# A change to a kernel

A Trainium2 kernel in Tile. Each change is traced through the code before it is run; then its result is given, and at the end why.

## The inputs

From the reference program:

~~~python
kernel_name = 'mk_cond_resid_d2_seqx_r4_52c477'
_drawn_inputs = setup_inputs
def setup_inputs(seed: int=0):
    np.random.seed(seed)
    _w = jnp.asarray
    def _rec_inputs():
        import jax
        import jax.numpy as jnp
        _rk = jax.random.key(seed)
        x = -0.000125 + 0.9999 * jax.random.normal(jax.random.fold_in(_rk, 1), (8, 256, 1024), jnp.float32)
        _lenS = 256 - jax.random.randint(jax.random.fold_in(_rk, 7), (8,), 0, max(1, 256 // 4) + 1, jnp.int32)
        _lenS2 = 256 - jax.random.randint(jax.random.fold_in(_rk, 8), (8,), 0, max(1, 256 // 4) + 1, jnp.int32)
        itok_B_0_7 = jax.random.randint(jax.random.fold_in(_rk, 11), (8,), 0, 8, jnp.int32)
        itok_B_0_15 = jax.random.randint(jax.random.fold_in(_rk, 12), (8,), 0, 16, jnp.int32)
        return (x, itok_B_0_7, itok_B_0_15)
    x, itok_B_0_7, itok_B_0_15 = _rec_inputs()
    def _L0_cond_setup():
        import jax, jax.numpy as jnp
        import numpy as np
        TOP_K = 2
        LANG_BIAS = 5.0
        SCALING = 32.0 / 16.0
        LANGUAGE_PAD_ID = -1
        key = jax.random.key(seed)
        ks = jax.random.split(key, 6)
        B, T, D, O, E, R = (4, 512, 1024, 1024, 8, 16)
        x = jax.random.normal(ks[0], (B, T, D), dtype=jnp.float32)
        language_ids = jax.random.randint(ks[1], (B,), 0, E).astype(jnp.int64)
        W = jax.random.normal(ks[2], (O, D), dtype=jnp.float32) * (1.0 / np.sqrt(D))
        Wr = jax.random.normal(ks[3], (E, D), dtype=jnp.float32) * (1.0 / np.sqrt(D))
        A = jax.random.normal(ks[4], (E, R, D), dtype=jnp.float32) * (1.0 / np.sqrt(D))
        Bm = jax.random.normal(ks[5], (O, R), dtype=jnp.float32) * 0.0
        Bm = jnp.broadcast_to(Bm, (E, O, R)) + jax.random.normal(ks[5], (E, O, R), dtype=jnp.float32) * 0.02
        return {'x': x, 'language_ids': language_ids, 'W': W, 'Wr': Wr, 'A': A, 'B': Bm}
    _L0_cond_all = _L0_cond_setup()
    _L0_cond_in = {k: v for k, v in _L0_cond_all.items() if k in ('W', 'Wr', 'A', 'B')}
    del _L0_cond_all
    def _L1_cond_setup():
        import jax, jax.numpy as jnp
        import numpy as np
        MAX_LORAS = 16
        IN, OUT = (1024, 1024)
        B, S = (8, 512)
        key = jax.random.key(seed)
        k1, k2, k3 = jax.random.split(key, 3)
        x = jax.random.normal(k1, (B, S, IN), dtype=jnp.float32)
        adapter_ids = jax.random.randint(k2, (B,), 0, MAX_LORAS)
        weight = jax.random.normal(k3, (MAX_LORAS, OUT, IN), dtype=jnp.float32) * 0.02
        return {'x': x, 'adapter_ids': adapter_ids, 'weight': weight}
    _L1_cond_all = _L1_cond_setup()
    _L1_cond_in = {k: v for k, v in _L1_cond_all.items() if k in ('weight',)}
    del _L1_cond_all
    return {'x': x, 'itok_B_0_7': itok_B_0_7, 'itok_B_0_15': itok_B_0_15, 'L0_cond_W': _L0_cond_in['W'], 'L0_cond_Wr': _L0_cond_in['Wr'], 'L0_cond_A': _L0_cond_in['A'], 'L0_cond_B': _L0_cond_in['B'], 'L1_cond_weight': _L1_cond_in['weight']}
def setup_inputs(seed=0):
    import zlib
    import numpy as np
    out = dict(_drawn_inputs(seed))
    spreads = {}
    factors = {'L0_cond_Wr': 4.977}
    for name, (base, spread) in spreads.items():
        noise = np.random.default_rng([zlib.crc32(name.encode()), seed]).standard_normal(out[name].shape)
        drawn = base * np.exp(spread * noise) if base else spread * noise
        out[name] = jnp.asarray(drawn.astype(out[name].dtype))
    for name, factor in factors.items():
        out[name] = (out[name] * factor).astype(out[name].dtype)
    return out
~~~

## The kernel

This version passes the check below.

~~~python
from contextlib import ExitStack
import concourse.bass as bass
import concourse.tile as tile
from concourse import mybir
from concourse.bass import ts
from concourse.masks import make_identity
from concourse._compat import with_exitstack
F32 = mybir.dt.float32
I32 = mybir.dt.int32
AF = mybir.ActivationFunctionType
ALU = mybir.AluOpType
AX = mybir.AxisListType
PSUM = bass.MemoryType.PSUM
P = 128
NE = 8
LANG_BIAS = 5.0
SCALING = 2.0
NEG = -3.0e38
@with_exitstack
def kernel_body(
    ctx: ExitStack,
    tc: tile.TileContext,
    xT: bass.AP,
    lang: bass.AP,
    adapt: bass.AP,
    wT: bass.AP,
    wrT: bass.AP,
    aT: bass.AP,
    bT: bass.AP,
    w1: bass.AP,
    out: bass.AP,
):
    nc = tc.nc
    D = O = 1024
    ER = aT.shape[2]
    E = NE
    R = ER // E
    NB = lang.shape[1]
    NAD = w1.shape[0]
    S = 256
    KC = D // P
    KH = KC // 2
    TB = 512
    NH = 2
    TH = 2 * TB
    Q = TB // 2
    C = TH // P
    G = 4
    EP = P // G
    KG = KC // G
    SH = S // 2
    OG = O // 2
    GH = OG // 2
    NGRP = NB * 2
    const = ctx.enter_context(tc.tile_pool(name="const", bufs=1))
    slots_p = ctx.enter_context(tc.tile_pool(name="slots", bufs=1))
    sub = ctx.enter_context(tc.tile_pool(name="sub", bufs=2))
    upool = ctx.enter_context(tc.tile_pool(name="upool", bufs=1))
    zpool = ctx.enter_context(tc.tile_pool(name="zpool", bufs=4))
    rpool = ctx.enter_context(tc.tile_pool(name="rpool", bufs=1))
    ps_acc = ctx.enter_context(tc.tile_pool(name="ps_acc", bufs=6, space=PSUM))
    ps_r = ctx.enter_context(tc.tile_pool(name="ps_r", bufs=1, space=PSUM))
    slot = [slots_p.tile([P, KH, TB], F32, name=f"slot{i}") for i in range(17)]
    wslot = [
        {"11": 0, "12": 1, "21": 2, "22": 3, "s1": 4},
        {"11": 4, "12": 1, "21": 0, "22": 2, "s1": 3},
    ]
    xslot = [{"11": 9, "12": 10, "21": 11, "22": 12}, {"11": 5, "12": 6, "21": 7, "22": 8}]
    yslot = [{"11": 13, "12": 14, "21": 15, "22": 16}, {"11": 9, "12": 10, "21": 11, "22": 12}]
    u3slot = [12, 8]
    rawslot = [(3, 1), (4, 0), (2, 7)]
    tslot = [[(6, 0), (6, 1), (5, 0)], [(5, 1), (8, 0), (8, 1)]]
    def wblk(h, ij):
        return slot[wslot[h][ij]]
    def xblk(h, ij):
        return slot[xslot[h][ij]]
    def quarter(blk, i, j):
        return blk[:, 2 * i : 2 * i + 2, j * Q : (j + 1) * Q]
    def yq(h, ij):
        return slot[yslot[h][ij]].rearrange("p k (c n) -> p k c n", c=2).rearrange(
            "p k c n -> p (k c) n"
        ).rearrange("p (q m) n -> p q m n", q=4)
    a_sb = const.tile([P, KC, ER], F32, name="a_sb")
    wr_sb = const.tile([P, KC, EP], F32, name="wr_sb")
    b_sb = const.tile([ER, O], F32, name="b_sb")
    ids = const.tile([P, 2, NB], I32, name="ids")
    def load_xk(h, i, j, k):
        nc.sync.dma_start(xblk(h, f"{i+1}{j+1}")[:, k, :], xT[h, i, j, :, k, :])
    def load_x(h, i, j):
        nc.sync.dma_start(xblk(h, f"{i+1}{j+1}"), xT[h, i, j])
    def load_w(h, i, j):
        nc.sync.dma_start(wblk(h, f"{i+1}{j+1}"), wT[i, j])
    for i in range(2):
        for k in range(KH):
            nc.scalar.dma_start(a_sb[:, i * KH + k, :], aT[:, i * KH + k, :])
            load_xk(0, i, 0, k)
    nc.scalar.dma_start(wr_sb, wrT)
    nc.scalar.dma_start(ids[:, 0, :], lang.partition_broadcast(P))
    nc.scalar.dma_start(ids[:, 1, :], adapt.partition_broadcast(P))
    load_w(0, 0, 0)
    load_x(0, 0, 1)
    load_x(0, 1, 1)
    load_w(0, 0, 1)
    nc.scalar.dma_start(b_sb, bT)
    load_w(0, 1, 0)
    load_w(0, 1, 1)
    ident = const.tile([P, P], F32, name="ident")
    make_identity(nc, ident)
    desc_i = const.tile([P, E], I32, name="desc_i")
    nc.gpsimd.iota(desc_i, pattern=[[-1, E]], base=E, channel_multiplier=0)
    ecol_i = const.tile([P, E], I32, name="ecol_i")
    nc.gpsimd.iota(ecol_i, pattern=[[1, E]], base=0, channel_multiplier=0)
    desc = const.tile([P, E], F32, name="desc")
    nc.vector.tensor_copy(desc, desc_i)
    ecol = const.tile([P, E], F32, name="ecol")
    nc.vector.tensor_copy(ecol, ecol_i)
    sel = const.tile([P, E], F32, name="sel")
    nc.vector.tensor_tensor(sel, ident[:, :E], ident[:, EP : EP + E], ALU.add)
    for g in range(2, G):
        nc.vector.tensor_tensor(sel, sel, ident[:, g * EP : g * EP + E], ALU.add)
    ids_f = const.tile([P, 2, NB], F32, name="ids_f")
    bias = const.tile([P, NB, E], F32, name="bias")
    aid_i = const.tile([P, NB], I32, name="aid_i")
    def use_ids():
        nc.vector.tensor_copy(ids_f, ids)
        nc.vector.tensor_tensor(
            bias,
            ids_f[:, 0, :].unsqueeze(2).to_broadcast([P, NB, E]),
            ecol.unsqueeze(1).to_broadcast([P, NB, E]),
            ALU.is_equal,
        )
        nc.vector.tensor_scalar(bias, bias, LANG_BIAS, None, ALU.mult)
        wrap = const.tile([P, NB], F32, name="wrap")
        nc.vector.tensor_scalar(wrap, ids_f[:, 1, :], 0.0, float(NAD), ALU.is_lt, ALU.mult)
        nc.vector.tensor_tensor(wrap, ids_f[:, 1, :], wrap, ALU.add)
        nc.vector.tensor_scalar(aid_i, wrap, 0.0, float(NAD - 1), ALU.max, ALU.min)
    def tt(out_, x, y, op):
        nc.vector.tensor_tensor(out_, x, y, op)
    def add(out_, x, y):
        tt(out_, x, y, ALU.add)
    def minus(out_, x, y):
        tt(out_, x, y, ALU.subtract)
    def add_identity(blk, start=0):
        d = blk
        d = bass.AP(d.tensor, d.offset, [d.ap[0], [TB + P, KH], [1, P]])
        add(d, d, ident.unsqueeze(1).to_broadcast([P, KH, P]))
    hT, lgT, gate8, hg = {}, {}, {}, {}
    ps_t = {}
    def project(h, j):
        ps_h = ps_r.tile([ER, TB], F32, name=f"ps_h_{h}_{j}", tag="r1")
        for k in range(KC):
            nc.tensor.matmul(
                ps_h,
                lhsT=a_sb[:, k, :],
                rhs=xblk(h, f"{k // KH + 1}{j+1}")[:, k % KH, :],
                start=(k == 0),
                stop=(k == KC - 1),
            )
        hT[h, j] = rpool.tile([ER, TB], F32, name=f"hT_{h}_{j}", tag=f"hT{j}")
        nc.scalar.copy(hT[h, j], ps_h)
    def route(h, j):
        ps_l = ps_r.tile([P, TB], F32, name=f"ps_l_{h}_{j}", tag="r2")
        for i in range(KG):
            for g in range(G):
                k = i * G + g
                nc.tensor.matmul(
                    ps_l[ts(g, EP), :],
                    lhsT=wr_sb[:, k, :],
                    rhs=xblk(h, f"{k // KH + 1}{j+1}")[:, k % KH, :],
                    start=(i == 0),
                    stop=(i == KG - 1),
                )
        lgT[h, j] = rpool.tile([P, TB], F32, name=f"lgT_{h}_{j}", tag=f"lgT{j}")
        nc.scalar.copy(lgT[h, j], ps_l)
    def logits(h):
        ps = ps_r.tile([P, C, E], F32, name=f"ps_t_{h}", tag="r2")
        for c in range(C):
            j, r = divmod(c, TB // P)
            nc.tensor.matmul(
                ps[:, c, :], lhsT=lgT[h, j][:, ts(r, P)], rhs=sel, start=True, stop=True
            )
        lg = rpool.tile([P, C, E], F32, name=f"lg_{h}", tag="lg")
        nbh, per = NB // NH, S // P
        add(
            lg.rearrange("p (b c) e -> p b c e", b=nbh),
            ps.rearrange("p (b c) e -> p b c e", b=nbh),
            bias[:, h * nbh : (h + 1) * nbh, :].unsqueeze(2).to_broadcast([P, nbh, per, E]),
        )
        gate8[h] = lg
    def first_max(src, h, n):
        m = rpool.tile([P, C], F32, name=f"m{n}_{h}", tag=f"m{n}")
        place = rpool.tile([P, C, E], F32, name=f"place{n}_{h}", tag=f"place{n}")
        first = rpool.tile([P, C], F32, name=f"first{n}_{h}", tag=f"first{n}")
        hot = rpool.tile([P, C, E], F32, name=f"hot{n}_{h}", tag=f"hot{n}")
        wide = [P, C, E]
        return m, hot, [
            lambda: nc.vector.tensor_reduce(m, src, AX.X, ALU.max),
            lambda: tt(place, src, m.unsqueeze(2).to_broadcast(wide), ALU.is_equal),
            lambda: tt(place, place, desc.unsqueeze(1).to_broadcast(wide), ALU.mult),
            lambda: nc.vector.tensor_reduce(first, place, AX.X, ALU.max),
            lambda: tt(hot, place, first.unsqueeze(2).to_broadcast(wide), ALU.is_equal),
        ]
    def gating(h):
        lg = gate8[h]
        m1, hot1, ops1 = first_max(lg, h, 1)
        rest = rpool.tile([P, C, E], F32, name=f"rest_{h}", tag="rest")
        m2, hot2, ops2 = first_max(rest, h, 2)
        dm = rpool.tile([P, C], F32, name=f"dm_{h}", tag="dm")
        ex = rpool.tile([P, C], F32, name=f"ex_{h}", tag="ex")
        den = rpool.tile([P, C], F32, name=f"den_{h}", tag="den")
        g1 = rpool.tile([P, C], F32, name=f"g1_{h}", tag="g1")
        g2 = rpool.tile([P, C], F32, name=f"g2_{h}", tag="g2")
        wide = [P, C, E]
        gate8[h] = hot1
        return ops1 + [
            lambda: nc.vector.scalar_tensor_tensor(rest, hot1, NEG, lg, ALU.mult, ALU.add)
        ] + ops2 + [
            lambda: minus(dm, m2, m1),
            lambda: nc.scalar.activation(ex, dm, AF.Exp),
            lambda: nc.vector.tensor_scalar(den, ex, 1.0, None, ALU.add),
            lambda: nc.vector.reciprocal(g1, den),
            lambda: nc.vector.tensor_scalar(g1, g1, SCALING, None, ALU.mult),
            lambda: tt(g2, g1, ex, ALU.mult),
            lambda: tt(hot1, hot1, g1.unsqueeze(2).to_broadcast(wide), ALU.mult),
            lambda: tt(hot2, hot2, g2.unsqueeze(2).to_broadcast(wide), ALU.mult),
            lambda: add(hot1, hot1, hot2),
        ]
    def apply_gates(h):
        hg[h] = rpool.tile([ER, TH], F32, name=f"hg_{h}", tag="hg")
        n = C // 2
        for j in range(2):
            gates = rpool.tile([P, n * E, R], F32, name=f"gates_{h}_{j}", tag=f"lgT{j}")
            nc.vector.tensor_copy(
                gates,
                gate8[h][:, j * n : (j + 1) * n, :]
                .rearrange("p c e -> p (c e)")
                .unsqueeze(2)
                .to_broadcast([P, n * E, R]),
            )
            ps_g = ps_r.tile([ER, TB], F32, name=f"ps_g_{h}_{j}", tag=f"r{j+1}")
            flat = gates.rearrange("p ce r -> p (ce r)")
            for c in range(n):
                nc.tensor.transpose(ps_g[:, ts(c, P)], flat[:, ts(c, ER)], ident)
            tt(hg[h][:, ts(j, TB)], ps_g, hT[h, j], ALU.mult)
    bdiff = const.tile([ER, OG + 3 * Q], F32, name="bdiff")
    def b_differences():
        minus(bdiff[:, :OG], b_sb[:, :OG], b_sb[:, OG:])
        for n, x in enumerate((b_sb[:, :OG], b_sb[:, OG:], bdiff[:, :OG])):
            minus(bdiff[:, OG + n * Q : OG + (n + 1) * Q], x[:, :Q], x[:, Q:])
    def b_part(rows):
        x = (b_sb[:, :OG], b_sb[:, OG:], bdiff[:, :OG])[rows]
        return x[:, :Q], x[:, Q:], bdiff[:, OG + rows * Q : OG + (rows + 1) * Q]
    todo = []
    def pump(n=1):
        for _ in range(n):
            if todo:
                todo.pop(0)()
    def flush():
        pump(len(todo))
    def halves(fn, out_, x, y):
        return [
            lambda c=c: fn(out_[:, 2 * c : 2 * c + 2, :], x[:, 2 * c : 2 * c + 2, :], y[:, 2 * c : 2 * c + 2, :])
            for c in range(2)
        ]
    subs = {}
    def make_subs(key, wb, xb):
        a = lambda i, j: quarter(wb, j, i)
        b = lambda i, j: quarter(xb, i, j)
        t = {}
        def op(name, fn, x, y):
            def run():
                bufs = 2 if name in ("s1", "s2", "t1", "t2") else 1
                t[name] = sub.tile([P, 2, Q], F32, name=f"{name}_{key}", tag=name, bufs=bufs)
                fn(t[name], *(t[v] if isinstance(v, str) else v for v in (x, y)))
            return run
        subs[key] = (a, b, t)
        return [
            op("s1", add, a(1, 0), a(1, 1)),
            op("s2", minus, "s1", a(0, 0)),
            op("t1", minus, b(0, 1), b(0, 0)),
            op("t2", minus, b(1, 1), "t1"),
            op("s3", minus, a(0, 0), a(1, 0)),
            op("t3", minus, b(1, 1), b(0, 1)),
            op("t4", minus, b(1, 0), "t2"),
            op("s4", minus, a(0, 1), "s2"),
        ]
    def product(key, base, dest, lora=None, tokens=None):
        a, b, t = subs.pop(key)
        bank = {}
        if lora is not None:
            up0, up1, up_d = b_part(lora)
            tok = lambda c: tokens[:, c * Q : (c + 1) * Q]
        def mm(name, lhs, rhs, first=False, up=None, c=0):
            if first:
                bank[name] = ps_acc.tile([P, 2, Q], F32, name=f"{name}_{key}", tag="acc")
            for k in range(2):
                for m in range(2):
                    nc.tensor.matmul(
                        bank[name][:, m, :],
                        lhsT=lhs[:, k, ts(m, P)],
                        rhs=rhs[:, k, :],
                        start=(first and k == 0 and m == 0),
                        stop=(k == 1),
                        skip_group_check=True,
                    )
            if up is not None and lora is not None:
                for m in range(2):
                    nc.tensor.matmul(
                        bank[name][:, m, :],
                        lhsT=up[:, ts(m, P)],
                        rhs=tok(c),
                        start=False,
                        stop=True,
                        skip_group_check=True,
                    )
            return bank[name]
        if lora is None:
            up0 = up1 = up_d = None
        u2 = upool.tile([P, 2, Q], F32, name=f"u2_{key}", tag="u2")
        u3 = upool.tile([P, 2, Q], F32, name=f"u3_{key}", tag="u3")
        A = mm("A", a(0, 0), b(0, 0), True)
        p1 = upool.tile([P, 3, 2, Q], F32, name=f"p1_{key}", tag="p1")
        if base is None:
            nc.scalar.copy(p1[:, 0], A)
            pump()
            p12 = p21 = p22 = p1[:, 0]
        else:
            add(p1, A.unsqueeze(1).to_broadcast([P, 3, 2, Q]), base[:, 1:4])
            p12, p21, p22 = p1[:, 0], p1[:, 1], p1[:, 2]
        B = mm("B", t["s2"], t["t2"], True)
        add(u2, B, p12)
        pump()
        A = mm("A", a(0, 1), b(1, 0), False, up0, 0)
        if base is None:
            nc.scalar.copy(dest[:, 0], A)
            pump()
        else:
            add(dest[:, 0], A, base[:, 0])
        pump()
        B = mm("B", t["s3"], t["t3"])
        add(u3, B, p22)
        pump()
        Cb = mm("C", t["s1"], t["t1"], True, up1, 1)
        add(dest[:, 3], Cb, u3)
        pump()
        B = mm("B", a(1, 1), t["t4"], False, up1, 0)
        add(dest[:, 2], B, p21)
        pump()
        Cb = mm("C", t["s4"], b(1, 1), False, up_d, 1)
        add(dest[:, 1], Cb, u2)
        flush()
    raws, tws, sums = {}, {}, {}
    def load_w1(n):
        b, g = divmod(n, 2)
        raws[n] = [slot[i] for i in rawslot[n % 3]]
        v = nc.sync.value_load(aid_i[0:1, b : b + 1], min_val=0, max_val=NAD - 1)
        for i in range(2):
            nc.sync.dma_start(raws[n][i], w1[bass.ds(v, 1), g, i].rearrange("a p k n -> p (a k) n"))
    def block(n, i, j):
        return raws[n][i][:, :, j * GH : (j + 1) * GH]
    def prep_w1(n):
        g = n % 2
        tws[n] = [slot[i].rearrange("p k (u n) -> p (k u) n", u=2)[:, 4 * v : 4 * v + 4, :] for i, v in tslot[g]]
        return [
            lambda: add_identity(raws[n][g]),
            lambda: minus(tws[n][0], block(n, 1, 1), block(n, 0, 1)),
            lambda: minus(block(n, 0, 1), block(n, 0, 1), block(n, 0, 0)),
            lambda: minus(tws[n][1], block(n, 1, 1), block(n, 0, 1)),
            lambda: minus(tws[n][2], block(n, 1, 0), tws[n][1]),
        ]
    def yhalf(b):
        h, r = divmod(b, NB // NH)
        j, c = divmod(r, 2)
        def half(i, k):
            blk = yq(h, f"{k+1}{j+1}")
            v = blk.rearrange("p (r c) m n -> p r c m n", c=2)[:, :, c]
            return v[:, :, :, i * SH : (i + 1) * SH]
        return half
    def prep_y(b):
        half = yhalf(b)
        def tile_of(i):
            t = sub.tile([P, 2, 2, SH], F32, name=f"sy{i}_{b}", tag=("s1", "s2", "t1", "t2")[i], bufs=2)
            sums[b].append(t)
            return t
        def s1():
            sums[b] = []
            add(tile_of(0), half(1, 0), half(1, 1))
        return [
            s1,
            lambda: minus(tile_of(1), sums[b][0], half(0, 0)),
            lambda: minus(tile_of(2), half(0, 0), half(1, 0)),
            lambda: minus(tile_of(3), half(0, 1), sums[b][1]),
        ]
    def adapter_group(n):
        b, g = divmod(n, 2)
        half = yhalf(b)
        s1, s2, s3, s4 = sums[b]
        t3, t2, t4n = tws.pop(n)
        t1 = block(n, 0, 1)
        bank = {}
        def mm(name, lhs, rhs, first=False):
            if first:
                bank[name] = ps_acc.tile([P, TB], F32, name=f"{name}1_{n}", tag="acc")
            for k in range(KH):
                nc.tensor.matmul(
                    bank[name][:, :GH],
                    lhsT=lhs[:, k // 2, k % 2, :],
                    rhs=rhs[:, k, :],
                    start=(first and k == 0),
                    stop=(k == KH - 1),
                    skip_group_check=True,
                )
            return bank[name][:, :GH]
        z = [zpool.tile([P, OG], F32, name=f"z_{n}_{i}", tag="z") for i in range(2)]
        p1 = upool.tile([P, GH], F32, name=f"q1_{n}", tag="p1")
        u2 = upool.tile([P, GH], F32, name=f"q2_{n}", tag="u2")
        u3 = upool.tile([P, GH], F32, name=f"q3_{n}", tag="u3")
        nc.scalar.copy(p1, mm("A", half(0, 0), block(n, 0, 0), True))
        pump()
        add(u2, mm("B", s2, t2, True), p1)
        pump()
        nc.scalar.copy(z[0][:, :GH], mm("A", half(0, 1), block(n, 1, 0)))
        pump()
        add(u3, mm("B", s3, t3), p1)
        pump()
        add(z[1][:, GH:], mm("C", s1, t1, True), u3)
        pump()
        add(z[1][:, :GH], mm("B", half(1, 1), t4n), p1)
        pump()
        add(z[0][:, GH:], mm("C", s4, block(n, 1, 1)), u2)
        flush()
        for i in (1, 0):
            r = b * S + i * SH
            nc.sync.dma_start(out[r : r + SH, ts(g, OG)], z[i])
        if n + 3 < NGRP:
            load_w1(n + 3)
    ctx.enter_context(tc.manual_schedule())
    w0 = lambda ij: wblk(0, ij)
    add_identity(w0("11"))
    for f in make_subs("0_1", w0("11"), xblk(0, "11")):
        f()
    use_ids()
    b_differences()
    add_identity(w0("22"))
    project(0, 0)
    route(0, 0)
    project(0, 1)
    route(0, 1)
    for h in range(NH):
        W = lambda ij, h=h: wblk(h, ij)
        X = lambda ij, h=h: xblk(h, ij)
        y11, y12, y21, y22 = (yq(h, ij) for ij in ("11", "12", "21", "22"))
        u3 = slot[u3slot[h]].rearrange("p k (c n) -> p (k c) n", c=2).rearrange(
            "p (q m) n -> p q m n", q=4
        )
        if h == 0:
            logits(0)
            todo += gating(0)
        todo += make_subs(f"{h}_2", W("12"), X("21"))
        todo += halves(add, W("s1"), W("21"), W("22"))
        product(f"{h}_1", None, y21)
        if h == 0:
            apply_gates(0)
            for i in range(2):
                for j in range(2):
                    load_x(1, i, j)
        todo += halves(minus, X("12"), X("12"), X("11"))
        todo += halves(minus, W("11"), W("s1"), W("11"))
        todo += make_subs(f"{h}_5", W("s1"), X("12"))
        tok = hg[h][:, :TB], hg[h][:, TB:]
        product(f"{h}_2", y21, y11, 0, tok[0])
        todo += halves(minus, W("12"), W("12"), W("11"))
        todo += make_subs(f"{h}_3", W("12"), X("22"))
        product(f"{h}_5", None, y22, 1, tok[1])
        if h == 0:
            load_w(1, 0, 0)
        todo += halves(minus, X("12"), X("22"), X("12"))
        todo += halves(minus, X("11"), X("12"), X("11"))
        todo += make_subs(f"{h}_6", W("11"), X("12"))
        product(f"{h}_3", None, y12, 2, tok[1])
        if h == 0:
            load_w(1, 0, 1)
            project(1, 0)
            route(1, 0)
        else:
            load_w1(0)
        todo += halves(minus, X("21"), X("21"), X("12"))
        todo += halves(minus, W("21"), W("22"), W("11"))
        todo += make_subs(f"{h}_7", W("21"), X("11"))
        y12b, y21b, y22b = (slot[yslot[h][ij]] for ij in ("12", "21", "22"))
        todo += halves(add, y12b, y12b, y22b)
        product(f"{h}_6", y21, y21)
        if h == 0:
            load_w(1, 1, 0)
            project(1, 1)
            route(1, 1)
        todo += make_subs(f"{h}_4", W("22"), X("21"))
        todo += halves(add, y12b, y12b, y21b)
        product(f"{h}_7", y21, u3)
        todo += halves(add, y22b, y22b, slot[u3slot[h]])
        if h == 0:
            load_w(1, 1, 1)
            todo += [lambda: add_identity(wblk(1, "11"))]
            todo += make_subs("1_1", wblk(1, "11"), xblk(1, "11"))
            logits(1)
            todo += gating(1)
        else:
            load_w1(1)
            todo += prep_w1(0)
            todo += prep_y(0)
        product(f"{h}_4", u3, y21, 1, tok[0])
        if h == 0:
            apply_gates(1)
            add_identity(wblk(1, "22"))
        else:
            load_w1(2)
    for n in range(NGRP):
        if n + 1 < NGRP:
            todo += prep_w1(n + 1)
        if n % 2 and n + 1 < NGRP:
            todo += prep_y((n + 1) // 2)
        adapter_group(n)
def kernel(
    x,
    itok_B_0_7,
    itok_B_0_15,
    L0_cond_W,
    L0_cond_Wr,
    L0_cond_A,
    L0_cond_B,
    L1_cond_weight,
):
    import numpy as np
    import concourse.bacc as bacc
    from concourse.bass_utils import run_bass_kernel_spmd
    x, W, Wr, A, Bm, W1 = (
        np.asarray(v) for v in (x, L0_cond_W, L0_cond_Wr, L0_cond_A, L0_cond_B, L1_cond_weight)
    )
    NB, S, D = x.shape
    O = W.shape[0]
    E, R, _ = A.shape
    def k_major(m):
        return m.T.reshape(D // P, P, m.shape[0]).transpose(1, 0, 2)
    arrays = {
        "xT": x.reshape(2, 2, 512, 2, 4, P).transpose(0, 3, 1, 5, 4, 2),
        "lang": np.asarray(itok_B_0_7).reshape(1, NB),
        "adapt": np.asarray(itok_B_0_15).reshape(1, NB),
        "wT": W.reshape(2, 512, 2, 4, P).transpose(0, 2, 4, 3, 1),
        "wrT": np.concatenate([k_major(Wr), np.zeros((P, D // P, P // 4 - E), Wr.dtype)], 2),
        "aT": k_major(A.reshape(E * R, D)),
        "bT": Bm.transpose(0, 2, 1).reshape(E * R, O),
        "w1": W1.reshape(-1, 2, O // 2, 2, 4, P).transpose(0, 1, 3, 5, 4, 2),
    }
    arrays = {f"{n}_dram": np.ascontiguousarray(a) for n, a in arrays.items()}
    nc = bacc.Bacc("TRN2", target_bir_lowering=False, num_devices=1)
    args = [
        nc.dram_tensor(n, a.shape, mybir.dt.from_np(a.dtype), kind="ExternalInput").ap()
        for n, a in arrays.items()
    ]
    args.append(nc.dram_tensor("out_dram", (NB * S, O), F32, kind="ExternalOutput").ap())
    with tile.TileContext(nc) as tc:
        kernel_body(tc, *args)
    r = run_bass_kernel_spmd(nc, [arrays], core_ids=[0])
    return r.results[0]["out_dram"].reshape(NB, S, O)
~~~

## The check

Each version is built for the chip and then run in the instruction-level simulator with its race detector on. The run must end, and the outputs must be finite and agree with the reference within bounds. A version can fail by a data race, a semaphore race, a deadlock, NaN or inf, wrong values, a read of memory that it has not written, or a refusal by the build. The simulator fills memory that was never written with NaN and refuses most reads of bytes that still belong to an earlier tile. Tile gives a tile its slot at its first write; tiles of one tag take their slots in the order in which the code first writes them, while other ready work may be reordered; a deadlock over slots is found when the kernel is built.

## Change 1, to the kernel above

~~~diff
--- before.py
+++ after.py
@@ -56,7 +56,7 @@
     slots_p = ctx.enter_context(tc.tile_pool(name="slots", bufs=1))
     sub = ctx.enter_context(tc.tile_pool(name="sub", bufs=2))
     upool = ctx.enter_context(tc.tile_pool(name="upool", bufs=1))
-    zpool = ctx.enter_context(tc.tile_pool(name="zpool", bufs=4))
+    zpool = ctx.enter_context(tc.tile_pool(name="zpool", bufs=2))
     rpool = ctx.enter_context(tc.tile_pool(name="rpool", bufs=1))
     ps_acc = ctx.enter_context(tc.tile_pool(name="ps_acc", bufs=6, space=PSUM))
     ps_r = ctx.enter_context(tc.tile_pool(name="ps_r", bufs=1, space=PSUM))
@@ -251,12 +251,11 @@
         x = (b_sb[:, :OG], b_sb[:, OG:], bdiff[:, :OG])[rows]
         return x[:, :Q], x[:, Q:], bdiff[:, OG + rows * Q : OG + (rows + 1) * Q]
     todo = []
-    def pump(n=1):
-        for _ in range(n):
-            if todo:
-                todo.pop(0)()
+    def pump(left):
+        for _ in range(-(-len(todo) // (left + 1))):
+            todo.pop(0)()
     def flush():
-        pump(len(todo))
+        pump(0)
     def halves(fn, out_, x, y):
         return [
             lambda c=c: fn(out_[:, 2 * c : 2 * c + 2, :], x[:, 2 * c : 2 * c + 2, :], y[:, 2 * c : 2 * c + 2, :])
@@ -269,8 +268,7 @@
         t = {}
         def op(name, fn, x, y):
             def run():
-                bufs = 2 if name in ("s1", "s2", "t1", "t2") else 1
-                t[name] = sub.tile([P, 2, Q], F32, name=f"{name}_{key}", tag=name, bufs=bufs)
+                t[name] = sub.tile([P, 2, Q], F32, name=f"{name}_{key}", tag=name)
                 fn(t[name], *(t[v] if isinstance(v, str) else v for v in (x, y)))
             return run
         subs[key] = (a, b, t)
@@ -316,36 +314,35 @@
             return bank[name]
         if lora is None:
             up0 = up1 = up_d = None
-        u2 = upool.tile([P, 2, Q], F32, name=f"u2_{key}", tag="u2")
-        u3 = upool.tile([P, 2, Q], F32, name=f"u3_{key}", tag="u3")
         A = mm("A", a(0, 0), b(0, 0), True)
         p1 = upool.tile([P, 3, 2, Q], F32, name=f"p1_{key}", tag="p1")
         if base is None:
             nc.scalar.copy(p1[:, 0], A)
-            pump()
+            pump(6)
             p12 = p21 = p22 = p1[:, 0]
+            u2, u3 = p1[:, 1], p1[:, 2]
         else:
             add(p1, A.unsqueeze(1).to_broadcast([P, 3, 2, Q]), base[:, 1:4])
             p12, p21, p22 = p1[:, 0], p1[:, 1], p1[:, 2]
+            u2, u3 = p12, p22
         B = mm("B", t["s2"], t["t2"], True)
         add(u2, B, p12)
-        pump()
+        pump(5)
         A = mm("A", a(0, 1), b(1, 0), False, up0, 0)
         if base is None:
             nc.scalar.copy(dest[:, 0], A)
-            pump()
         else:
             add(dest[:, 0], A, base[:, 0])
-        pump()
+        pump(4)
         B = mm("B", t["s3"], t["t3"])
         add(u3, B, p22)
-        pump()
+        pump(3)
         Cb = mm("C", t["s1"], t["t1"], True, up1, 1)
         add(dest[:, 3], Cb, u3)
-        pump()
+        pump(2)
         B = mm("B", a(1, 1), t["t4"], False, up1, 0)
         add(dest[:, 2], B, p21)
-        pump()
+        pump(1)
         Cb = mm("C", t["s4"], b(1, 1), False, up_d, 1)
         add(dest[:, 1], Cb, u2)
         flush()
@@ -379,7 +376,7 @@
     def prep_y(b):
         half = yhalf(b)
         def tile_of(i):
-            t = sub.tile([P, 2, 2, SH], F32, name=f"sy{i}_{b}", tag=("s1", "s2", "t1", "t2")[i], bufs=2)
+            t = sub.tile([P, 2, 2, SH], F32, name=f"sy{i}_{b}", tag=("s1", "s2", "t1", "t2")[i])
             sums[b].append(t)
             return t
         def s1():
@@ -412,21 +409,20 @@
                 )
             return bank[name][:, :GH]
         z = [zpool.tile([P, OG], F32, name=f"z_{n}_{i}", tag="z") for i in range(2)]
-        p1 = upool.tile([P, GH], F32, name=f"q1_{n}", tag="p1")
-        u2 = upool.tile([P, GH], F32, name=f"q2_{n}", tag="u2")
-        u3 = upool.tile([P, GH], F32, name=f"q3_{n}", tag="u3")
+        p = upool.tile([P, 3, GH], F32, name=f"q_{n}", tag="p1")
+        p1, u2, u3 = p[:, 0], p[:, 1], p[:, 2]
         nc.scalar.copy(p1, mm("A", half(0, 0), block(n, 0, 0), True))
-        pump()
+        pump(6)
         add(u2, mm("B", s2, t2, True), p1)
-        pump()
+        pump(5)
         nc.scalar.copy(z[0][:, :GH], mm("A", half(0, 1), block(n, 1, 0)))
-        pump()
+        pump(4)
         add(u3, mm("B", s3, t3), p1)
-        pump()
+        pump(3)
         add(z[1][:, GH:], mm("C", s1, t1, True), u3)
-        pump()
+        pump(2)
         add(z[1][:, :GH], mm("B", half(1, 1), t4n), p1)
-        pump()
+        pump(1)
         add(z[0][:, GH:], mm("C", s4, block(n, 1, 1)), u2)
         flush()
         for i in (1, 0):
@@ -459,8 +455,8 @@
         todo += make_subs(f"{h}_2", W("12"), X("21"))
         todo += halves(add, W("s1"), W("21"), W("22"))
         product(f"{h}_1", None, y21)
-        if h == 0:
-            apply_gates(0)
+        apply_gates(h)
+        if h == 0:
             for i in range(2):
                 for j in range(2):
                     load_x(1, i, j)
@@ -510,7 +506,6 @@
             todo += prep_y(0)
         product(f"{h}_4", u3, y21, 1, tok[0])
         if h == 0:
-            apply_gates(1)
             add_identity(wblk(1, "22"))
         else:
             load_w1(2)
~~~

### Trace

1. The hunks, in order.
 - `zpool` goes from `bufs=4` to `bufs=2` (tag `z`, [P, 512] F32).
 - `pump(n=1)` becomes `pump(left)`, which pops `ceil(len(todo)/(left+1))`; `flush` is `pump(0)`.
 - `make_subs` drops its `bufs`, so s3, s4, t3, t4 inherit the pool's `bufs=2`.
 - `product`: the u2/u3 tiles go and become views of `p1`; pumps are numbered 6..1.
 - `prep_y` drops an explicit `bufs=2`.
 - `adapter_group`: one tile `p` [P, 3, GH] on tag `p1` replaces three tiles; same pump numbers.
 - `apply_gates(h)` runs for both h after product `h_1`; the early `apply_gates(1)` goes.

2. Space. A sub tile is 2*256*4 = 2048 bytes. Sub had 4*2 + 4*1 = 12 slots and now has 16: +8192. Upool had 6144 + 2048 + 2048 and now has 6144 (the adapter's 3*256*4 = 3072 fits that slot): -4096. Zpool goes from 4*2048 to 2*2048: -4096. Net growth is 0 bytes and PSUM pools are untouched, so allocation is no tighter than in the version that builds.

3. `pump` arithmetic. In product `0_1`, todo holds gating's 5+1+5+9 = 20, then 8 subs, then 2 halves: 30. `pump(6)` pops ceil(30/7) = 5, leaving 25; `pump(5)` pops 5, leaving 20; then 4 each time leaves 16, 12, 8, 4 after the next calls, and `flush` takes 4. On a base product the first call is `pump(5)`. With an empty list, `-(-0 // k)` is 0, so there is no pop from an empty list. No call without an argument remains. Every product still ends with todo empty.

4. Popping earlier moves writes ahead of matmuls of the running product. Does any popped write hit an operand that the running product still reads? The direct reads are a(0,0), a(0,1), a(1,1) and b(0,0), b(1,0), b(1,1).
 - Product 1 (W11, X11): pops gating, subs of W12/X21, and s1 = W21+W22. No hit.
 - Product 2 (W12, X21): writes X12 and W11, subs 5. No hit.
 - Product 5 (s1, X12): writes W12. No hit.
 - Product 3 (W12, X22): writes X12 and X11. No hit.
 - Product 6 (W11, X12): writes X21, W21 and y12; base and dest are y21. No hit.
 - Product 7 (W21, X11): subs of W22/X21, y12 += y21; dest is u3 in slot 12 or 8, the dead X22. y21 is only read as base.
 - Product 4 (W22, X21): y22 += u3, where u3 is base only; y21 is dest, and its reader y12 += y21 was flushed in product 7.
 The order is harmless everywhere in the first phase.

5. Slots shared between phases. In product `0_4` the list has identity and subs on slots 4 and 5, while W22 and X21 are slots 3 and 11. In `1_1`, s1 is slot 3, whose last reader was `0_4`. In `1_4`, `prep_w1(0)` writes raws in slots 3 and 1 and t tiles in slots 6 and 5; the running operands are slots 2 and 7, with base slot 8 and dest slot 11. No overlap.

6. Sub slots: could DVE wait for a slot whose reader is emitted later? During product n, generation n is live and the new one is n+1. For example t4 of `0_2` may now be written before `B = mm("B", a(1, 1), t["t4"], ...)` of `0_1` is issued; with one buffer that would be a cycle, since DVE would wait on PE work whose bank follows later DVE adds. Tag t4 now has 2 slots. Generation n+2 starts only after product n's last matmul in program order. `prep_y(0)` in `1_4` is likewise the second generation, and `prep_y(b+1)` runs in the odd group while only b's tiles are live. Two slots suffice.

7. The u2/u3 views. With `base is None`, ACT writes p1[:,0]; u2 is p1[:,1] and u3 is p1[:,2], each written by `add(u2, B, p12)` or `add(u3, B, p22)` before its read. p1[:,0] survives until `add(dest[:, 2], B, p21)`. With a base, u2 is p12 and u3 is p22: in-place adds with exact overlap. p12 has no later reader except as u2, p22 none except as u3, and p21 = p1[:,1] is untouched. Shapes remain [P, 2, Q], one PSUM and one SBUF input, within the Trainium skill's page on PSUM, which permits one PSUM tensor input for VectorE.

8. Tag p1 with one buffer now lives until `add(dest[:, 1], Cb, u2)`. The next product's A matmul goes to another of 6 acc slots; its ACT copy or DVE add into p1 waits for that add, which DVE has earlier in its queue. There is no backward dependence, so this costs a stall only.

9. Adapter groups. p[:,0] is written by `nc.scalar.copy(p1, ...)`, and p[:,1], p[:,2] by the adds, all before being read; p1 last feeds z[1][:, :GH]. The name `p` does not collide with `P`. During group n the pops touch raws[n+1] and tws of the other parity: for n=0, raws slots 4, 0 and t slots 5(upper), 8, against 3, 1 and 6, 5(lower). For n=7, raws are (4,0) running and (2,7) prepared. At n=15 todo is empty.

10. z with two slots. Group 0 first writes z0 (ACT), then z1 (DVE); the sync queue stores z1, then z0. Group 1's z0 waits for a store of group 0, issued before `load_w1(3)`. That load waits for raws[0] readers, all in group 0, and for aid_i. Can a store wait on group 1? It reads only group 0's z, so no cycle forms. z halves are both written before the store.

11. Moved `apply_gates(1)`. Its inputs are gate8[1] (hot1, finished by `0_4`'s flush) and hT[1, j] (written in `project(1, j)`). Does anything recycle their single slots during `1_1`? That product allocates no rpool tile, so no. `gates_1_j` takes tag lgT{j} after `logits(1)` read lgT[1, j]. ps_g takes r1 and r2 after ps_h_1_1 and ps_t_1 were evacuated. hg_1 replaces hg_0, last read as tok[0] in `0_4`. Reader side: `tok = hg[h]...` stands after the call, and `1_1` has `lora=None`. The `add_identity(wblk(1, "22"))` stays before the s1 sum of h=1.

12. Weighing. The riskiest new access is the earlier write of s3/s4/t3/t4 of the next product while the current one still needs its own; the inherited `bufs=2` of `sub` closes it. The reordered in-place sums close by step 4, and the aliasing by step 7. No fault was found, so the forecast is a pass, with small doubt over slot waits.

Verdict before the run: it passes the check (chance of passing: 93 in 100).

### Result

The version passed the check. It also gave the right result on a Trainium2 chip.

## Why change 1 passed

A near version deadlocked:

~~~text
DeadlockException: Deadlock detected!
Tile t4_1_1_784 (needed by I-785, InstTensorTensor from kernel.py::138) is waiting for a slot of tag 't4' of pool 'sub' (bufs=1); all of that tag's slots are held by t4_0_4_705.
If the tiles on a line above must be live at the same time, raise bufs= for their tag or give some of them another tag.
  line 558, in kernel: with tile.TileContext(nc) as tc:
~~~

From that version to this one:

~~~diff
--- before.py
+++ after.py
@@ -57,5 +57,5 @@
     sub = ctx.enter_context(tc.tile_pool(name="sub", bufs=2))
     upool = ctx.enter_context(tc.tile_pool(name="upool", bufs=1))
-    zpool = ctx.enter_context(tc.tile_pool(name="zpool", bufs=4))
+    zpool = ctx.enter_context(tc.tile_pool(name="zpool", bufs=2))
     rpool = ctx.enter_context(tc.tile_pool(name="rpool", bufs=1))
     ps_acc = ctx.enter_context(tc.tile_pool(name="ps_acc", bufs=6, space=PSUM))
@@ -269,6 +269,5 @@
         def op(name, fn, x, y):
             def run():
-                bufs = 2 if name in ("s1", "s2", "t1", "t2") else 1
-                t[name] = sub.tile([P, 2, Q], F32, name=f"{name}_{key}", tag=name, bufs=bufs)
+                t[name] = sub.tile([P, 2, Q], F32, name=f"{name}_{key}", tag=name)
                 fn(t[name], *(t[v] if isinstance(v, str) else v for v in (x, y)))
             return run
@@ -316,6 +315,4 @@
         if lora is None:
             up0 = up1 = up_d = None
-        u2 = upool.tile([P, 2, Q], F32, name=f"u2_{key}", tag="u2")
-        u3 = upool.tile([P, 2, Q], F32, name=f"u3_{key}", tag="u3")
         A = mm("A", a(0, 0), b(0, 0), True)
         p1 = upool.tile([P, 3, 2, Q], F32, name=f"p1_{key}", tag="p1")
@@ -324,7 +321,9 @@
             pump(6)
             p12 = p21 = p22 = p1[:, 0]
+            u2, u3 = p1[:, 1], p1[:, 2]
         else:
             add(p1, A.unsqueeze(1).to_broadcast([P, 3, 2, Q]), base[:, 1:4])
             p12, p21, p22 = p1[:, 0], p1[:, 1], p1[:, 2]
+            u2, u3 = p12, p22
         B = mm("B", t["s2"], t["t2"], True)
         add(u2, B, p12)
@@ -378,5 +377,5 @@
         half = yhalf(b)
         def tile_of(i):
-            t = sub.tile([P, 2, 2, SH], F32, name=f"sy{i}_{b}", tag=("s1", "s2", "t1", "t2")[i], bufs=2)
+            t = sub.tile([P, 2, 2, SH], F32, name=f"sy{i}_{b}", tag=("s1", "s2", "t1", "t2")[i])
             sums[b].append(t)
             return t
@@ -411,7 +410,6 @@
             return bank[name][:, :GH]
         z = [zpool.tile([P, OG], F32, name=f"z_{n}_{i}", tag="z") for i in range(2)]
-        p1 = upool.tile([P, GH], F32, name=f"q1_{n}", tag="p1")
-        u2 = upool.tile([P, GH], F32, name=f"q2_{n}", tag="u2")
-        u3 = upool.tile([P, GH], F32, name=f"q3_{n}", tag="u3")
+        p = upool.tile([P, 3, GH], F32, name=f"q_{n}", tag="p1")
+        p1, u2, u3 = p[:, 0], p[:, 1], p[:, 2]
         nc.scalar.copy(p1, mm("A", half(0, 0), block(n, 0, 0), True))
         pump(6)
~~~

The easiest place to break is product `0_4`. Its `todo` holds 31 entries: 2 halves, the identity add, 8 operand differences for `1_1` and 20 gating steps. `pump(5)` pops 6 and `pump(4)` pops 5, so `t4_1_1`, the tenth, is written before `add(u3, B, p22)` is issued. `t4_0_4` is still needed by `mm("B", a(1, 1), t["t4"], False, up1, 0)`. That matmul accumulates into bank B, so it must follow the u3 add, which stands behind the `t4_1_1` write on the Vector engine.

With one slot this closes a cycle: the write waits for the matmul, the matmul for the u3 add, and the add for the write. The message names `t4_1_1_784` waiting and `t4_0_4_705` holding the slot of tag `t4`, `bufs=1`; the rest of the cycle is read from the code and is likely. Dropping the `bufs` override gives `t4` the pool's two slots, so the write proceeds.

The rule is from the code and the message: a tag needs a slot for each tile live at once. The original kernel had one `t4` slot too, but its one-entry `pump()` popped at most 6 entries before that matmul, and `t4` was never earlier than seventh.

The trace in hindsight. The forecast was right, and step 6 decided it: it named the t4 hazard, the cycle through later Vector adds and the second slot that closes it. Its example is wrong: "t4 of `0_2` may now be written before" the t4 matmul of `0_1`. There the 20 gating steps come first, so t4 is entry 27, only 22 are popped before that matmul, and t4 falls to the flush. The pair that closes the cycle is `t4_0_4` and `t4_1_1` in `0_4`. Two details elsewhere are also loose, without harm to the conclusion. Step 5 has `prep_w1(0)` write slots 3 and 1, but with `g` equal to 0 it writes only slot 3 of the two and reads slot 1. Step 10 puts the readers of `raws[0]` "all in group 0", but `prep_w1(0)` already reads them in `1_4`, which is earlier still. The near run settles that the second t4 slot was needed. The pass settles the doubt over slot waits.

To carry over. When deferred work is issued earlier inside a product under `manual_schedule`, count which queue entry allocates each operand tile and whether its predecessor's last reader depends on a later instruction of the same engine; if so, one slot is not enough: give the tag a second slot, give one of the tiles another tag, or issue the entry later.
